# A change to a kernel

A Trainium2 kernel in raw Bass. Each change is traced through the code before it is run; then its result is given, and at the end why.

## The inputs

From the reference program:

~~~python
kernel_name = 'mk_conv_preact_d2_conv_nchw256_23fb9d'
~~~

The reference program's inputs, by name, type and shape:

~~~text
x: float32 [16, 256, 64, 64]
L0_conv_base_kernel: float32 [8, 32, 32, 3, 3]
L0_conv_ap_w1: float32 [64, 256]
L0_conv_ap_b1: float32 [64]
L0_conv_ap_w2: float32 [8, 64]
L0_conv_ap_b2: float32 [8]
L0_conv_meta_w1: float32 [64, 256]
L0_conv_meta_b1: float32 [64]
L0_conv_meta_w2: float32 [256, 64]
L0_conv_meta_b2: float32 [256]
L1_conv_Wq: float32 [256, 256]
L1_conv_bq: float32 [256]
L1_conv_Wkv: float32 [512, 256]
L1_conv_bkv: float32 [512]
L1_conv_Wproj: float32 [256, 256]
L1_conv_bproj: float32 [256]
L1_conv_dwc_w: float32 [32, 1, 5, 5]
L1_conv_dwc_b: float32 [32]
L1_conv_scale_param: float32 [1, 1, 256]
~~~

## The kernel

This version passes the check below. Parts that the changes do not touch are left out, as marked.

~~~python
import concourse.bass as bass
from concourse import mybir
from contextlib import ExitStack
def conv_then_focused_attention(
    nc: bass.Bass,
    x: bass.AP,
    conv_w: bass.AP,
    mlp_w1: bass.AP,
    mlp_b1: bass.AP,
    mlp_w2: bass.AP,
    mlp_b2: bass.AP,
    wqkv: bass.AP,
# ... lines 13 to 20 left out
):
# ... lines 22 to 26 left out
    B, C, N = x.shape
    P = 128
    HALVES = C // P
    IMG = 64
    UNIT = 512
    NU = N // UNIT
    TPU = UNIT // P
    NT = N // P
    HD = 32
    HEADS = C // HD
# ... lines 37 to 39 left out
    NS = IMG // STRIP
    SROWS, SCOLS = STRIP + 2, IMG + 2
    PROWS = SROWS // 2
    NPARTS = 2 * HALVES * NS
# ... lines 44 to 53 left out
    with ctx:
# ... lines 55 to 60 left out
        X = sb("X", [P, HALVES, N])
        XHL = sb("XHL", [P, 2, HALVES, N], f16)
        V = sb("V", [P, HD, 2, NT * HEADS], f16)
        FM = V[:, :, :, :].rearrange("p c a n -> p (c a n)").bitcast(f32).rearrange("p (c n) -> p c n", c=HD)
        TP = sb("TP", [P, HD, 3, 2, P], f16)
# ... lines 66 to 72 left out
        KB = sb("KB", [P, HALVES, TAPS, HD])
# ... lines 74 to 84 left out
        S = WK[:, 0:SN].bitcast(f16).rearrange("p (g a r c) -> p g a r c", g=2, a=2, r=SROWS)
# ... lines 86 to 88 left out
        XN = sb("XN", [P, 2, PROWS * IMG])
        ROT = XN[:, 0, :].rearrange("p (h t o) -> p h t o", h=HALVES, t=TAPS)
        RTMP = XN[:, 1, :].rearrange("p (h t o) -> p h t o", h=HALVES, t=TAPS)
        O = sb("O", [P, 2, 2 * C])
        OT = sb("OT", [P, 2, HALVES, UNIT], f16)
        Y = sb("Y", [P, HALVES, UNIT])
        TR = sb("TR", [P, UNIT])
# ... lines 96 to 98 left out
        DWB = sb("DWB", [P, HD])
        CK = sb("CK", [P, 2])
        XX = sb("XX", [P, 2, TAPS])
        ST = sb("ST", [P, HALVES, NU, 6])
# ... lines 103 to 105 left out
        PR = sb("PR", [P, 9, HALVES])
        SC0, BI0, SC1, BI1, MODA, STDN, CBN, STDC, CBC = (PR[:, i, :] for i in range(9))
# ... lines 108 to 116 left out
        Z = sb("Z", [P, 2, HEADS])
# ... lines 118 to 121 left out
        (m_b, m_bv, m_db, s_t, m_t, a_w, inv_a, inv_a2, den_eps, a_v, v_fac, a_t, fm_fac, a_o, a_p, out_fac,
         a_r, conv_fac, v_bound, spare) = (col(4 + i) for i in range(20))
        F = [pb("F0"), pb("F1")]
        VAB = ctx.enter_context(nc.psum_tensor("VAB", [P, 2, 512], f32))
# ... lines 126 to 131 stand in the diff
        x_in = sem("x_in")
        y_out = [sem("y_out0"), sem("y_out1")]
        set_dve = sem("set_dve")
        set_act = sem("set_act")
# ... lines 136 to 148 left out
        norm_rdy = sem("norm_rdy")
# ... lines 150 to 154 left out
        xn_rdy, h_rdy, l_rdy = sem("xn_rdy"), sem("h_rdy"), sem("l_rdy")
        border = sem("border")
        conv_full, x1_rdy = sem("conv_full"), sem("x1_rdy")
# ... lines 158 to 162 left out
        state_full, state_rdy = sem("state_full"), sem("state_rdy")
        dw_full, fm_rdy = sem("dw_full"), sem("fm_rdy")
        qt_rdy, attn_full, o_rdy = sem("qt_rdy"), sem("attn_full"), sem("o_rdy")
        ot_full, oh_rdy, ol_rdy = sem("ot_full"), sem("oh_rdy"), sem("ol_rdy")
# ... lines 167 to 173 stand in the diff
        block = ctx.enter_context(nc.Block())
        VF = V[:, :, :, :].rearrange("p c a n -> p (c a n)").bitcast(f32)
        wq32 = VF[:, 0:1536].rearrange("p (h n) -> p h n", h=HALVES)
        bq32 = VF[:, 1536:2304]
# ... lines 178 to 184 left out
        CH2 = HD // 2
        TS = XHL[:, :, :, :].rearrange("p a h n -> p (a h n)").bitcast(f32)[:, 0:CH2 * 3 * P].rearrange(
            "p (c k n) -> p c k n", c=CH2, k=3)
        REVS = CH2 * 3 * P // 512
        REV = XN[:, 1, 0:P]
        TPM = TP[:, :, :, :, :].rearrange("p c k a n -> p (c k) a n")
        def strip_rows(s, p):
            lo, hi = PROWS * p, PROWS * (p + 1)
            if s == 0 and p == 0:
                lo = 1
            if s == NS - 1 and p == 1:
                hi -= 1
            return lo, hi, STRIP * s - 1 + lo
        def alive(u):
            return lambda d: 0 <= 2 * u + d < PAIRS
        def always(d):
            return True
        def carry(eng):
            eng.sem_inc(carried, 1)
        @block.sync
        def _(sp):
# ... lines 206 to 221 left out
            def load(c, u):
                sp.dma_start(X[:, :, bass.ds(u * UNIT, UNIT)],
                             xv[bass.ds(c, 1), :, :, bass.ds(u * UNIT, UNIT)].rearrange("b p h n -> p (b h) n")
                             ).then_inc(x_in, 16)
            def store(b, u):
                for h in range(HALVES):
                    sp.wait_ge(y_rdy, (b * NU + u) * HALVES + h + 1 + Y_CR)
                    sp.dma_start(ov[bass.ds(b, 1), :, h, bass.ds(u * UNIT, UNIT)].rearrange("b p n -> p (b n)"),
                                 Y[:, h, :]).then_inc(y_out[h], 16)
            def load_next(c, u):
                sp.wait_ge(xn_rdy, (c - 1) * 2 * NPARTS + NPARTS + HALVES * (u + 1))
                load(c, u)
            with sp.Fori(0, NU) as u:
                load(0, u)
            for rnd in range(2):
                if rnd == 1:
                    sp.wait_ge(rev_full, REVS)
                for rin in range(2):
                    for rout in range(2):
                        for k in range(3):
                            dy = 2 * (k - 1) + rin - rout + 3
                            src = bass.AP(dw_rows.tensor, (rnd * CH2 * 7 + dy) * P,
                                          [[1, IMG], [7 * P, CH2], [1, IMG]])
                            sp.dma_start(TS[IMG * rin:IMG * (rin + 1), :, k, IMG * rout:IMG * (rout + 1)],
                                         src).then_inc(taps_in, 16)
# ... lines 247 to 255 left out
            for h in range(HALVES):
                sp.wait_ge(y_out[h], 16 * (B * NU + OUT_CR))
        @block.gpsimd
        def _(pool):
# ... lines 260 to 278 left out
            pool.sem_inc(l_rdy, L_CR)
            pool.wait_ge(ready, 1)
            def low(n, dst, hi, src):
                pool.wait_ge(xn_rdy, n + 1)
                pool.wait_ge(h_rdy, n + 1)
                carry(pool)
                g.tensor_tensor(dst, src, hi, ALU.subtract).then_inc(l_rdy, 1)
            def conv_inputs(c, first):
                if not first:
                    pool.wait_ge(cube_used, (c - 1) * 2 * PAIRS + PAIRS + USED_CR)
                    carry(pool)
                for h in range(HALVES):
                    for s in range(NS):
                        i = h * NS + s
                        gi = c * HALVES * NS + i
                        if not first or i >= 2:
                            pool.wait_ge(conv_full, 2 * gi - 2)
                            carry(pool)
# ... lines 297 to 304 left out
                        for p in range(2):
                            lo, hi, _ = strip_rows(s, p)
                            low(c * 2 * NPARTS + 2 * i + p, buf[:, 1, lo:hi, 1:SCOLS - 1],
                                buf[:, 0, lo:hi, 1:SCOLS - 1],
                                XN[:, p, 0:(hi - lo) * IMG].rearrange("p (r c) -> p r c", c=IMG))
            def attn_input(c, u, h):
                low(c * 2 * NPARTS + NPARTS + HALVES * u + h, XHL[:, 1, h, bass.ds(u * UNIT, UNIT)],
                    XHL[:, 0, h, bass.ds(u * UNIT, UNIT)], XN[:, h, 0:UNIT])
            def add_depthwise(b, u, p):
                m = b * PAIRS + 2 * u + p
                pool.wait_ge(z_rdy, 4 * m + 4)
                carry(pool)
                o = O[:, p, :].rearrange("p (t c e) -> p t c e", t=2, c=HD)
                fm = FM[:, :, bass.ds((u * TPU + 2 * p) * HEADS, 2 * HEADS)].rearrange("p c (t e) -> p t c e", t=2)
                g.tensor_tensor(o, o, fm, ALU.add).then_inc(o_rdy, 2)
            def residual(b, u, h):
                pool.wait_ge(y_rdy, (b * NU + u) * HALVES + h + Y_CR)
                carry(pool)
                g.tensor_tensor(TR[:, :], XHL[:, 0, h, bass.ds(u * UNIT, UNIT)],
                                XHL[:, 1, h, bass.ds(u * UNIT, UNIT)], ALU.add).then_inc(tr_rdy, 1)
            def batch(b, last):
                pool.wait_ge(attn_full, b * NT + AT_CR)
                carry(pool)
                g.memset(VT[:, :, :, :, P:P + 1], 1.0).then_inc(ones_rdy, 1)
                if not last:
# ... lines 330 to 341 stand in the diff
                with pool.Fori(3, NU + 1) as u:
                    step(u, True, True)
                for u in (NU + 1, NU + 2):
                    step(u, False, True)
            conv_inputs(0, True)
            with pool.Fori(0, NU) as u:
                for h in range(HALVES):
                    attn_input(0, u, h)
            with pool.Fori(0, B - 1) as b:
# ... lines 351 to 353 left out
        def _(dve):
# ... lines 355 to 366 left out
            for s, n in ((x1_rdy, X1_CR), (f_max, MAX_CR), (f_cube, CUBE_CR), (v_lo, VLO_CR), (o_rdy, O_CR),
                         (ol_rdy, OL_CR), (cube_used, USED_CR),
# ... lines 369 to 375 left out
            v.tensor_scalar(W_D, W_C, 1.0, None, ALU.add).then_inc(soft_rdy, 1)
            dve.wait_ge(soft_rdy, 2)
            setup(v.tensor_scalar(W_B, W_D, -1.0, None, ALU.add))
            setup(v.tensor_scalar(W_F, W_B, 0.0, None, ALU.is_equal))
            setup(v.tensor_tensor(W_B, W_B, W_F, ALU.add))
# ... lines 381 to 385 left out
            setup(v.tensor_tensor(W_B, W_B, W_F, ALU.add))
            setup(v.tensor_scalar(W_A, sc32, 0.0, None, ALU.max))
            setup(v.tensor_tensor(W_B, W_B, W_A, ALU.add))
# ... lines 389 to 393 left out
            for j in range(2):
                cs = slice(j * C, (j + 1) * C)
                setup(v.scalar_tensor_tensor(bq32[:, cs], bq32[:, cs], FOCUS_EPS, W_B, ALU.add, ALU.mult))
            for dst, src in ((S6[:, 0:1], wq32), (S6[:, 1:2], wq32[:, :, 2 * C:3 * C]), (S6[:, 3:4], wp32)):
                setup(v.tensor_reduce(dst, src, AX.XY, ALU.max, apply_absolute_value=True))
            setup(v.tensor_reduce(S6[:, 2:3], KB[:, :, :, :].rearrange("p h t o -> p (h t o)"), AX.X, ALU.max,
                                  apply_absolute_value=True))
            setup(v.tensor_reduce(m_b, bq32, AX.X, ALU.max, apply_absolute_value=True))
            setup(v.tensor_reduce(m_bv, bq32[:, 2 * C:3 * C], AX.X, ALU.max, apply_absolute_value=True))
            setup(v.tensor_reduce(m_db, DWB[:, :], AX.X, ALU.max, apply_absolute_value=True))
            setup(v.tensor_reduce(m_t, dt32, AX.X, ALU.max, apply_absolute_value=True))
# ... lines 405 to 447 left out
            for i in range(2 * REVS):
                dve.wait_ge(tp_act, i + 1)
                hi, lo = (TPM[:, 4 * i:4 * i + 4, j, :] for j in range(2))
# ... lines 451 to 457 left out
            def means(c, layer):
                dve.wait_ge(stats_rdy, (2 * c + layer + 1) * HALVES * NU)
# ... lines 460 to 464 left out
            def spreads(c, layer):
# ... lines 466 to 469 left out
                v.tensor_tensor(SPREAD, SPREAD, MV[:, :, 1], ALU.add).then_inc(spread_rdy, 1)
            def variance(c, layer):
                dve.wait_ge(spread_mm, 2 * c + layer + 1)
                v.tensor_scalar(VAR, SM[:, 2:4], GN_EPS, None, ALU.add).then_inc(var_rdy, 1)
            def scale_and_bias(c, layer):
                dve.wait_ge(root_rdy, 2 * c + layer + 1)
                link(c, v.reciprocal(STD, ROOT))
                link(c, v.tensor_tensor(STD, STD, VAR, ALU.mult))
                link(c, v.tensor_tensor(STD, STD, ROOT, ALU.add))
                link(c, v.tensor_scalar(STD, STD, 0.5, None, ALU.mult))
                link(c, v.reciprocal(RSTD, STD))
                sc, bi = (SC0, BI0) if layer == 0 else (SC1, BI1)
                link(c, v.tensor_scalar(sc, RSTD, XS, None, ALU.mult))
                if layer == 1:
                    link(c, v.tensor_scalar(STDN, STD, 1.0 / XS, None, ALU.mult))
                    link(c, v.tensor_tensor(CBN, MEAN, BP[:, :], ALU.add))
                else:
                    v.tensor_tensor(POOLED, DEV, RSTD, ALU.mult).then_inc(pooled_rdy, 1)
                v.scalar_tensor_tensor(bi, MEAN, -1.0, sc, ALU.mult, ALU.mult).then_inc(norm_rdy, 1)
            def hidden(c):
                dve.wait_ge(hid_mm, c + 1)
                link(c, v.tensor_tensor(HID[:, 2:3], SM[:, 4:5], B1[:, :], ALU.add))
                for k in range(2):
                    r = slice(64 * k, 64 * k + 64)
                    v.tensor_scalar(HID[r, k:k + 1], HID[r, 2:3], 0.0, None, ALU.max).then_inc(hid_rdy, 1)
            def heads(c):
                dve.wait_ge(z_mm, c + 1)
                v.tensor_tensor(ZB[:, 0:2, :], SM[:, 8:12].rearrange("p (h k) -> p k h", k=2), B2[:, :, :],
                                ALU.add).then_inc(zb_rdy, 1)
            def rotation(c):
# ... lines 500 to 505 left out
                for k in range(2):
                    for h in range(HALVES):
                        s = SIN[:, 0, h:h + 1] if k == 0 else SIN[:, 2, h:h + 1]
                        link(c, v.scalar_tensor_tensor(TT[:, k, h, :], XX[:, 1 - k, :], s, TT[:, k, h, :],
                                                       ALU.mult, ALU.add))
# ... lines 511 to 513 left out
                link(c, v.tensor_tensor(TW[:, 1], TW[:, 0], TW[:, 2], ALU.add))
                link(c, v.tensor_scalar(TW[:, 1], TW[:, 1], -1.0, 1.0, ALU.mult, ALU.add))
# ... lines 516 to 518 left out
                for j in range(TAPS):
                    cj = COEF[:, j, :].rearrange("p (h t) -> p h t", h=HALVES).unsqueeze(3).broadcast_to(
                        [P, HALVES, TAPS, HD])
                    kj = KB[:, :, j, :].unsqueeze(2).broadcast_to([P, HALVES, TAPS, HD])
                    link(c, v.tensor_tensor(ROT if j == 0 else RTMP, cj, kj, ALU.mult))
                    if j:
                        link(c, v.tensor_tensor(ROT, ROT, RTMP, ALU.add))
# ... lines 526 to 530 left out
            def x_stats(c, u):
                for h in range(HALVES):
                    v.bn_stats(ST[:, h, bass.ds(u, 1), :].rearrange("p u s -> p (u s)"),
                               X[:, h, bass.ds(u * UNIT, UNIT)]).then_inc(stats_rdy, 1)
            def conv_steps(c, first):
                if not first:
                    dve.wait_ge(cube_used, (c - 1) * 2 * PAIRS + PAIRS + USED_CR)
                def high(i):
# ... lines 539 to 541 left out
                    for p in range(2):
                        n = c * 2 * NPARTS + 2 * i + p
                        lo, hi, _ = strip_rows(s, p)
                        dve.wait_ge(xn_rdy, n + 1)
                        v.tensor_copy(S[:, i % 2, 0, lo:hi, 1:SCOLS - 1],
                                      XN[:, p, 0:(hi - lo) * IMG].rearrange("p (r c) -> p r c", c=IMG)
                                      ).then_inc(h_rdy, 1)
                def evacuate(i):
                    h, s = divmod(i, NS)
                    for q in range(2):
                        n = c * CHUNKS + 2 * i + q
                        tok = slice((2 * s + q) * UNIT, (2 * s + q + 1) * UNIT)
                        dve.wait_ge(conv_full, n + 1)
                        v.scalar_tensor_tensor(X[:, h, tok], VA[q][:, :], MODA[:, h:h + 1], X[:, h, tok],
                                               ALU.mult, ALU.add).then_inc(x1_rdy, 1)
                        dve.wait_ge(x1_rdy, n + 1 + X1_CR)
                        v.bn_stats(ST[:, h, 2 * s + q, :], X[:, h, tok]).then_inc(stats_rdy, 1)
# ... lines 559 to 561 left out
                    evacuate(i - 1)
                evacuate(HALVES * NS - 1)
            def attn_input(c, u, h, first):
                n = c * 2 * NPARTS + NPARTS + HALVES * u + h
# ... lines 566 to 577 stand in the diff
                v.tensor_tensor(K0[:, p, :].rearrange("p (t n) -> p t n", t=2),
                                F[p][:, :].rearrange("p (t n) -> p t n", t=2), fl, ALU.max).then_inc(f_max, 1)
            def cube(n, p):
                dve.wait_ge(f_sq, 2 * (n + 1))
# ... lines 582 to 595 left out
            def low_v(b, u, p):
                m = b * PAIRS + 2 * u + p
                dve.wait_ge(v_hi, m + 1)
                dve.wait_ge(v_true, m + 1)
                for t in range(2):
                    dst = bass.ds((u * TPU + 2 * p + t) * HEADS, HEADS)
                    last = v.scalar_tensor_tensor(
                        V[:, :, 1, dst], VA[p][:, t * C:(t + 1) * C].rearrange("p (c h) -> p c h", c=HD), v_fac,
                        V[:, :, 0, dst], ALU.mult, ALU.subtract)
# ... lines 605 to 616 stand in the diff
                v.tensor_copy(PR[:, 7:9, :], PR[:, 5:7, :]).then_inc(kept, 1)
            def state(b):
                dve.wait_ge(state_full, b + 1)
                for h in range(HALVES):
# ... lines 621 to 626 left out
            def denominators(b, u, p):
# ... lines 628 to 631 left out
                den = bass.AP(av.tensor, av.offset, [list(av.ap[0]), [512, 2], [KVC + P, HALVES], [1, HPH]])
                eps = NORM[:, 2 * p:2 * p + 2].unsqueeze(2).unsqueeze(3).broadcast_to([P, 2, HALVES, HPH])
                v.tensor_tensor(zh, den, eps, ALU.add).then_inc(z_rdy, 1)
# ... lines 635 to 638 left out
            def quotients(b, u, p):
                m = b * PAIRS + 2 * u + p
                dve.wait_ge(z_rdy, 4 * m + 2)
                for t in range(2):
                    v.tensor_tensor(O[:, p, t * C:(t + 1) * C].rearrange("p (c h f) -> p h c f", c=HD, h=HALVES),
                                    VA[t][:, HPH:HPH + C].rearrange("p (h c f) -> p h c f", h=HALVES, c=HD),
                                    zh[:, t].unsqueeze(2).broadcast_to([P, HALVES, HD, HPH]), ALU.mult
                                    ).then_inc(z_rdy, 1)
            def finish(b, u, h):
                e = (b * NU + u) * HALVES + h
                dve.wait_ge(y_act, e + 1 + YA_CR)
                dve.wait_ge(tr_rdy, e + 1)
                v.scalar_tensor_tensor(Y[:, h, :], TR[:, :], STDC[:, h:h + 1], Y[:, h, :], ALU.mult,
                                       ALU.add).then_inc(y_rdy, 1)
            def low_out(b, u, p):
                m = b * PAIRS + 2 * u + p
                dve.wait_ge(oh_rdy, m + 1)
                hi, lo = (OT[:, i, :, 2 * P * p:2 * P * (p + 1)] for i in range(2))
                v.scalar_tensor_tensor(lo, T[1][:, :].rearrange("p (h n) -> p h n", h=HALVES), a_o, hi, ALU.mult,
                                       ALU.subtract).then_inc(ol_rdy, 1)
            def step_q(b, u, p, live, nxt):
                n = b * 2 * PAIRS + PAIRS + 2 * u + p
                if live(p):
# ... lines 662 to 671 stand in the diff
                    cube(n, p)
                if live(p - 2):
                    inverses(b, u - 1, p)
                if live(p - 2):
                    quotients(b, u - 1, p)
                if nxt:
                    attn_input(b + 1, u - 3, p, False)
            def batch(b, last):
                keep(b)
                for p in range(2):
                    step_kv(b, 0, p, p > 0)
                if not last:
                    dve.wait_ge(x_in, 16 * NU * (b + 2))
                    carry(dve)
                with dve.Fori(1, 5) as u:
                    for p in range(2):
                        step_kv(b, u, p, True)
                        if not last:
# ... lines 690 to 696 stand in the diff
                for u in range(5, NU):
                    for p in range(2):
                        step_kv(b, u, p, True)
                        if not last:
# ... lines 701 to 704 left out
                low_v(b, NU - 1, 1)
                state(b)
                if not last:
                    dve.wait_ge(l_rdy, (b + 1) * 2 * NPARTS + L_CR)
# ... lines 709 to 711 left out
                small = iter((lambda: spreads(b + 1, 1), lambda: variance(b + 1, 1),
                              lambda: scale_and_bias(b + 1, 1), lambda: None))
                for u in range(2):
                    for p in range(2):
                        step_q(b, u, p, alive(u), False)
                        if not last:
                            next(small)()
# ... lines 719 to 727 stand in the diff
                for u in range(NU, NU + 3):
                    for p in range(2):
                        step_q(b, u, p, alive(u), not last)
            dve.wait_ge(x_in, 16 * NU)
            with dve.Fori(0, NU) as u:
                x_stats(0, u)
            steps[1] = 0
            for stage in (means, spreads, variance, scale_and_bias):
                stage(0, 0)
            hidden(0)
            heads(0)
            rotation(0)
            conv_steps(0, True)
# ... lines 741 to 747 stand in the diff
            with dve.Fori(0, B - 1) as b:
                batch(b, False)
            batch(B - 1, True)
        @block.scalar
        def _(act):
# ... lines 753 to 758 left out
            for s, n in ((f_six, SIX_CR), (fm_rdy, FM_CR), (y_act, YA_CR)):
                act.sem_inc(s, n)
            for i in range(2 * REVS):
                act.wait_ge(rev_full, i + 1)
                a.activation(TPM[:, 4 * i:4 * i + 4, 0, :], F[i % 2][:, :].rearrange("p (m n) -> p m n", m=4),
                             ACT.Copy, scale=a_t).then_inc(tp_act, 1)
# ... lines 765 to 767 left out
            def squash(c):
                act.wait_ge(zb_rdy, c + 1)
                a.activation(ZB[:, 2, :], ZB[:, 0, :], ACT.Tanh).then_inc(squash_rdy, 1)
                a.activation(ZB[:, 3, :], ZB[:, 1, :], ACT.Sigmoid)
                act.wait_ge(squash_rdy, c + 1)
                a.activation(SIN[:, 0, :], ZB[:, 2, :], ACT.Sin, scale=QUARTER_PI).then_inc(trig_rdy, 1)
                a.activation(SIN[:, 1, :], ZB[:, 2, :], ACT.Sin, scale=QUARTER_PI, bias=CK[:, 0:1]
                             ).then_inc(trig_rdy, 1)
            def kernel_block(c, q):
                act.wait_ge(rot_rdy, c + 1)
                r = slice(32 * q, 32 * q + 32)
                a.copy(BD[r, 0, :, :, r], ROT[r]).then_inc(bd_hi, 1)
            def conv_input(c, h, s, p):
                n = c * 2 * NPARTS + 2 * (h * NS + s) + p
                lo, hi, row = strip_rows(s, p)
                act.wait_ge(l_rdy, n + 1)
                a.activation(XN[:, p, 0:(hi - lo) * IMG],
                             X[:, h, row * IMG:(row + hi - lo) * IMG], ACT.Identity,
                             scale=SC0[:, h:h + 1], bias=BI0[:, h:h + 1]).then_inc(xn_rdy, 1)
            def first_conv_inputs(c):
                act.wait_ge(norm_rdy, 2 * c + 1)
# ... lines 789 to 791 left out
            def conv_inputs(c):
                for h in range(HALVES):
                    for s in range(NS):
# ... lines 795 to 800 stand in the diff
                act.wait_ge(f_six, 2 * n + 2)
                for t in range(2):
                    ts = slice(t * C, (t + 1) * C)
                    a.activation(K2[:, p, ts], K0[:, p, ts], ACT.Square, scale=inv_a,
                                 accum_out=S2[:, 2 * p + t:2 * p + t + 1]).then_inc(f_sq, 1)
            def sixths(n, p):
                act.wait_ge(f_cube, n + 1 + CUBE_CR)
                for t in range(2):
                    a.activation(K2[:, p, t * C:(t + 1) * C], K3[:, p, t * C:(t + 1) * C], ACT.Square, scale=inv_a,
                                 accum_out=S6[:, 2 * p + t:2 * p + t + 1]).then_inc(f_six, 1)
            def norms(n, p, factor):
                cs = slice(2 * p, 2 * p + 2)
                act.wait_ge(f_ratio, 2 * (n + 1))
# ... lines 814 to 822 stand in the diff
                                        VA[p][:, t * C:(t + 1) * C].rearrange("p (c h) -> p c h", c=HD),
                                        ACT.Copy, scale=v_fac)
                last.then_inc(v_hi, 1)
                act.wait_ge(cube_used, n + 1)
                for t in range(2):
                    last = a.activation(
                        VT[:, p, t, :, 0:P].rearrange("p h (c f) -> p h c f", c=HD),
                        VA[p][:, t * C:(t + 1) * C].rearrange("p (c h f) -> p h c f", c=HD, h=HALVES),
                        ACT.Copy, scale=inv_a)
                last.then_inc(v_true, 1)
                sixths(n, p)
# ... lines 834 to 843 stand in the diff
                act.wait_ge(cube_used, b * 2 * PAIRS + PAIRS + 2 * u + p + 1 + USED_CR)
                a.copy(QT[:, p, :, :], T[0][:, :].rearrange("p (h n) -> p h n", h=HALVES)).then_inc(qt_rdy, 1)
            def output(b, u, h):
                e = (b * NU + u) * HALVES + h
                act.wait_ge(y_full, e + 1)
                act.wait_ge(y_out[h], 16 * (b * NU + u + OUT_CR))
                a.activation(Y[:, h, :], (PP, SM)[h][:, :], ACT.Identity, scale=out_fac, bias=CBC[:, h:h + 1]
                             ).then_inc(y_act, 1)
            def high_out(b, u, p):
                act.wait_ge(ot_full, b * PAIRS + 2 * u + p + 1)
# ... lines 854 to 860 stand in the diff
                if live(p - 4):
                    high_out(b, u - 2, p)
                if live(p):
                    squares(n, p)
                if live(p - 1):
# ... lines 866 to 871 stand in the diff
                    output(b, u - 2, 0)
            def batch(b, last):
                for p in range(2):
                    step_kv(b, 0, p, p > 0)
                with act.Fori(1, 5) as u:
                    for p in range(2):
                        step_kv(b, u, p, True)
                for u in range(5, NU):
                    for p in range(2):
# ... lines 881 to 906 stand in the diff
                kernel_block(0, q)
# ... lines 908 to 913 stand in the diff
        @block.tensor
        def _(pe):
            t_ = nc.tensor
            def group_mean(c, layer):
                pe.wait_ge(mean_rdy, 2 * c + layer + 1)
                t_.matmul(SM[:, 0:2], GM[:, :], DEV, start=True, stop=True).then_inc(mean_mm, 1)
            def group_spread(c, layer):
                pe.wait_ge(spread_rdy, 2 * c + layer + 1)
                t_.matmul(SM[:, 2:4], GM[:, :], SPREAD, start=True, stop=True).then_inc(spread_mm, 1)
            def hidden(c):
                pe.wait_ge(pooled_rdy, c + 1)
                for h in range(HALVES):
                    last = t_.matmul(SM[:, 4:5], W1[:, h, :], POOLED[:, h:h + 1], start=(h == 0), stop=(h == 1))
                last.then_inc(hid_mm, 1)
            def heads(c):
                pe.wait_ge(hid_rdy, 2 * (c + 1))
                for h in range(HALVES):
                    o = 8 + 2 * h
                    last = t_.matmul(SM[:, o:o + 2], W2[:, h * P:(h + 1) * P], HID[:, 0:2], start=True, stop=True)
                last.then_inc(z_mm, 1)
            PASSES = ((0, 0), (0, 1), (1, 0))
            def convolution(c):
                with pe.Fori(0, HALVES) as h:
                    for s in range(NS):
                        i = h * NS + s
                        pe.wait_ge(h_rdy, c * 2 * NPARTS + 2 * i + 2)
                        pe.wait_ge(l_rdy, c * 2 * NPARTS + 2 * i + 2 + L_CR)
                        pe.wait_ge(border, 3 * (c * HALVES * NS + i + 1))
                        for q in range(2):
                            pe.wait_ge(x1_rdy, c * CHUNKS + 2 * i + q + 1)
                            k = 0
                            for wa, xa in PASSES:
                                for t in range(TAPS):
                                    y0 = 8 * q + t // 3
                                    last = t_.matmul(VA[q][:, :], BD[:, wa, bass.ds(h, 1), t, :].rearrange(
# ... lines 949 to 952 left out
            def project(b, u, p, banks):
                for bank, c0 in banks:
                    for t in range(2):
                        at = bass.ds(u * UNIT + (2 * p + t) * P, P)
                        o = bank[p][:, t * C:(t + 1) * C]
                        k = 0
                        for h, xa in ((0, 0), (1, 0), (0, 1), (1, 1)):
                            for wa in (0, 1) if xa == 0 else (0,):
                                t_.matmul(o, XHL[:, xa, h, at], WQ[:, wa, h, c0:c0 + C], start=(k == 0), stop=False)
                                k += 1
                        last = t_.matmul(o, ONES[:, :], BQ[:, c0:c0 + C], start=False, stop=True)
                    last.then_inc(f_full if bank is F else v_full, 1)
            def accumulate_state(b, u, p):
# ... lines 966 to 968 left out
                for t in range(2):
                    for h in range(HALVES):
                        last = t_.matmul(T[h][:, 0:P + 1], K3[:, p, t * C + h * P:t * C + (h + 1) * P],
                                         VT[:, p, t, h, 0:P + 1], start=False, stop=False)
                last.then_inc(cube_used, 1)
            def step_kv(b, u, p, started):
                pe.wait_ge(f_max, b * 2 * PAIRS + 2 * u + p + 1)
                pe.wait_ge(v_lo, b * PAIRS + 2 * u + p + 1)
                pe.wait_ge(h_rdy, b * 2 * NPARTS + NPARTS + HALVES * (u + 1))
                pe.wait_ge(l_rdy, b * 2 * NPARTS + NPARTS + HALVES * (u + 1) + L_CR)
                project(b, u, p, ((F, C), (VA, 2 * C)))
                if started:
                    accumulate_state(b, u - 1 + p, 1 - p)
# ... lines 982 to 993 stand in the diff
            def transpose_q(b, u, p):
                n = b * 2 * PAIRS + PAIRS + 2 * u + p
                pe.wait_ge(f_cube, n + 1 + CUBE_CR)
                pe.wait_ge(qt_rdy, b * PAIRS + 2 * u + p + QT_CR)
                for h in range(HALVES):
                    for t in range(2):
                        last = t_.transpose(T[0][:, (2 * h + t) * P:(2 * h + t + 1) * P],
                                            K3[:, p, t * C + h * P:t * C + (h + 1) * P], ID[:, :])
                last.then_inc(cube_used, 1)
            def attention(b, u, p):
                pe.wait_ge(qt_rdy, b * PAIRS + 2 * u + p + 1 + QT_CR)
                pe.wait_ge(o_rdy, 2 * (b * PAIRS + 2 * u + p) + O_CR)
                for t in range(2):
                    for h in range(HALVES):
                        last = t_.matmul(VA[t][:, h * KVC:(h + 1) * KVC], QT[:, p, h, t * P:(t + 1) * P],
                                         KVS[:, h, :], start=True, stop=True)
                    last.then_inc(attn_full, 1)
            def transpose_o(b, u, p):
                pe.wait_ge(o_rdy, b * NT + u * TPU + 2 * p + 2 + O_CR)
                pe.wait_ge(ol_rdy, b * PAIRS + 2 * u + p + OL_CR)
                for h in range(HALVES):
                    for t in range(2):
                        last = t_.transpose(T[1][:, (2 * h + t) * P:(2 * h + t + 1) * P],
                                            O[:, p, t * C + h * P:t * C + (h + 1) * P], ID[:, :])
                last.then_inc(ot_full, 1)
            def output(b, u, h):
                pe.wait_ge(ol_rdy, b * PAIRS + 2 * (u + 1) + OL_CR)
                pe.wait_ge(y_act, (b * NU + u) * HALVES + h + 1)
                k = 0
                for kk in range(HALVES):
                    for wa, xa in PASSES:
                        last = t_.matmul((PP, SM)[h][:, :], WP[:, wa, kk, h * P:(h + 1) * P], OT[:, xa, kk, :],
# ... lines 1026 to 1028 left out
            def step_q(b, u, p, live):
                if live(p):
                    pe.wait_ge(f_max, b * 2 * PAIRS + PAIRS + 2 * u + p + 1)
                    project(b, u, p, ((F, 0),))
                if live(p - 1):
                    transpose_q(b, u - 1 + p, 1 - p)
                if live(p - 2):
                    attention(b, u - 1, p)
                if p == 1 and live(-4):
                    for h in range(HALVES):
                        output(b, u - 2, h)
                if live(p - 3):
                    transpose_o(b, u - 2 + p, 1 - p)
            def batch(b, last):
                pe.wait_ge(ol_rdy, b * PAIRS + OL_CR)
# ... lines 1044 to 1058 stand in the diff
                        if not last and 2 * u + p in small:
                            small[2 * u + p]()
                accumulate_state(b, NU - 1, 1)
                for h in range(HALVES):
                    fin = t_.matmul(T[h][:, 0:P + 2], ONES[0:32, :], ZEROS, start=False, stop=True)
                fin.then_inc(state_full, 1)
                pe.wait_ge(v_lo, PAIRS * (b + 1) + VLO_CR)
                pe.wait_ge(f_max, b * 2 * PAIRS + PAIRS + MAX_CR)
                carry(pe)
                depthwise(b)
                if not last:
                    pe.wait_ge(bd_lo, 4 * (b + 2))
                    carry(pe)
                    convolution(b + 1)
                    pe.wait_ge(x1_rdy, CHUNKS * (b + 2) + X1_CR)
                pe.wait_ge(fm_rdy, HD * (b + 1) + FM_CR)
                pe.wait_ge(state_rdy, 4 * HPH * (b + 1))
                for u in range(2):
                    for p in range(2):
                        step_q(b, u, p, alive(u))
                        if not last and u == 0:
                            (group_mean, group_spread)[p](b + 1, 1)
                with pe.Fori(2, NU) as u:
                    for p in range(2):
                        step_q(b, u, p, always)
                for u in (NU, NU + 1):
                    for p in range(2):
                        step_q(b, u, p, alive(u))
            pe.wait_ge(ready, 1)
            pe.wait_ge(set_pool, 8)
            tsm = XHL[:, :, :, :].rearrange("p a h n -> p (a h n)").bitcast(f32)
            for i in range(2 * REVS):
# ... lines 1091 to 1094 left out
                t_.matmul(F[i % 2][:, :], REV, tsm[:, 512 * j:512 * j + 512], start=True, stop=True
# ... lines 1096 to 1098 left out
            hidden(0)
            heads(0)
# ... lines 1101 to 1105 left out
            with pe.Fori(0, B - 1) as b:
                batch(b, False)
            batch(B - 1, True)
def kernel(x, L0_conv_base_kernel, L0_conv_ap_w1, L0_conv_ap_b1, L0_conv_ap_w2, L0_conv_ap_b2, L0_conv_meta_w1,
# ... lines 1110 to 1115 left out
    B, C, H, W = x.shape
    G, HD = L0_conv_base_kernel.shape[0:2]
    order = np.arange(C).reshape(G, HD).T.reshape(-1)
    wkv, bkv = np.asarray(L1_conv_Wkv), np.asarray(L1_conv_bkv)
    taps = np.asarray(L1_conv_dwc_w).reshape(HD, 5, 5)
    arrays = {
        "x": np.asarray(x).reshape(B, C, H * W),
        "conv_w": np.asarray(L0_conv_base_kernel).transpose(0, 2, 3, 4, 1).reshape(C, 9, HD),
        "mlp_w1": np.concatenate([np.asarray(L0_conv_ap_w1), np.asarray(L0_conv_meta_w1)], 0).T,
        "mlp_b1": np.concatenate([np.asarray(L0_conv_ap_b1), np.asarray(L0_conv_meta_b1)]).reshape(-1, 1),
        "mlp_w2": np.concatenate([np.repeat(np.asarray(L0_conv_ap_w2).T, HD, axis=1),
                                  np.asarray(L0_conv_meta_w2).T], 0),
        "mlp_b2": np.concatenate([np.repeat(np.asarray(L0_conv_ap_b2), HD), np.asarray(L0_conv_meta_b2)]
# ... lines 1129 to 1136 left out
        "dw_b": np.asarray(L1_conv_dwc_b).reshape(1, HD),
# ... lines 1138 to 1145 left out
~~~

## The check

Each version is built for the chip and then run in the instruction-level simulator with its race detector on. The run must end, and the outputs must be finite and agree with the reference within bounds. A version can fail by a data race, a semaphore race, a deadlock, NaN or inf, wrong values, a read of memory that it has not written, or a refusal by the build. The simulator fills memory that was never written with NaN and refuses most reads of bytes that still belong to an earlier tile.

## Change 1, to the kernel above

~~~diff
--- before.py
+++ after.py
@@ -126,6 +126,7 @@
         VA = [VAB[:, 0, :], VAB[:, 1, :]]
         T = [pb("T0"), pb("T1")]
         PP = pb("PP")
+        DW = [F[0], F[1], VA[0], VA[1]]
         SM = pb("SM")
         w_in = sem("w_in")
         taps_in = sem("taps_in")
@@ -167,7 +168,7 @@
         y_full, y_act, y_rdy = sem("y_full"), sem("y_act"), sem("y_rdy")
         tr_rdy, kept = sem("tr_rdy"), sem("kept")
         L_CR, X1_CR, MAX_CR, CUBE_CR, USED_CR, SIX_CR = 2, 2, 2, 2, 2, 4
-        VLO_CR, FM_CR, O_CR, OL_CR, YA_CR = 2, 2, 2, 2, 2
+        VLO_CR, FM_CR, O_CR, OL_CR, YA_CR = 2, 4, 2, 2, 2
         Y_CR, AT_CR, OUT_CR, QT_CR = 1, 1, 1, 1
         N_W = 12
         N_CHAIN = 59
@@ -330,12 +331,13 @@
                     conv_inputs(b + 1, False)
                 def step(u, add, rest):
                     for p in range(2):
-                        if rest:
-                            residual(b, u - 3, p)
+                        if rest and not (isinstance(u, int) and u == NU + 2 and p == 1):
+                            residual(b, u - 3 + p, 1 - p)
                         if add:
                             add_depthwise(b, u - 1, p)
                         if rest and not last:
                             attn_input(b + 1, u - 3, p)
+                residual(b, 0, 0)
                 pool.wait_ge(fm_rdy, HD * (b + 1) + FM_CR)
                 for u in (1, 2):
                     step(u, True, False)
@@ -566,12 +568,8 @@
                 if not first:
                     dve.wait_ge(tr_rdy, ((c - 1) * NU + u) * HALVES + h + 1)
                     dve.wait_ge(f_full, (c - 1) * 2 * PAIRS + PAIRS + 2 * (u + 1))
-                dve.wait_ge(l_rdy, n + 1)
-                src = X[:, h, bass.ds(u * UNIT, UNIT)]
-                v.tensor_scalar(XHL[:, 0, h, bass.ds(u * UNIT, UNIT)], src, SC1[:, h:h + 1], BI1[:, h:h + 1],
-                                ALU.mult, ALU.add).then_inc(h_rdy, 1)
-                v.tensor_scalar(XN[:, h, 0:UNIT], src, SC1[:, h:h + 1], BI1[:, h:h + 1], ALU.mult, ALU.add
-                                ).then_inc(xn_rdy, 1)
+                dve.wait_ge(xn_rdy, n + 1)
+                v.tensor_copy(XHL[:, 0, h, bass.ds(u * UNIT, UNIT)], XN[:, h, 0:UNIT]).then_inc(h_rdy, 1)
             def floor_max(n, p):
                 dve.wait_ge(f_full, n + 1)
                 fl = FL[:, :].unsqueeze(1).broadcast_to([P, 2, C])
@@ -605,12 +603,11 @@
                 last.then_inc(v_lo, 1)
             def step_kv(b, u, p, started):
                 n = b * 2 * PAIRS + 2 * u + p
+                floor_max(n, p)
                 if started:
                     ratio(n - 1, 1 - p, S2, S6)
-                floor_max(n, p)
-                if started:
+                    low_v(b, u - 1 + p, 1 - p)
                     scale_k(n - 1, 1 - p)
-                    low_v(b, u - 1 + p, 1 - p)
                 cube(n, p)
             def keep(b):
                 dve.wait_ge(y_rdy, b * NU * HALVES + Y_CR)
@@ -662,10 +659,10 @@
                     floor_max(n, p)
                 if live(p - 1):
                     ratio(n - 1, 1 - p, S6, S2)
+                if live(-6):
+                    finish(b, u - 3, p)
                 if live(p - 4):
                     low_out(b, u - 2, p)
-                if live(-6):
-                    finish(b, u - 3, p)
                 if live(p - 2):
                     denominators(b, u - 1, p)
                 if live(p):
@@ -690,7 +687,7 @@
                             x_stats(b + 1, 2 * (u - 1) + p)
                 steps[1] = 0
                 small = iter((lambda: spreads(b + 1, 0), lambda: variance(b + 1, 0),
-                              lambda: (scale_and_bias(b + 1, 0)), lambda: hidden(b + 1), lambda: heads(b + 1),
+                              lambda: scale_and_bias(b + 1, 0), lambda: hidden(b + 1), lambda: heads(b + 1),
                               lambda: None))
                 if not last:
                     means(b + 1, 0)
@@ -719,9 +716,6 @@
                 assert last or steps[1] == N_CHAIN, steps
                 for p in range(2):
                     step_q(b, 2, p, alive(2), False)
-                if not last:
-                    dve.wait_ge(norm_rdy, 2 * (b + 1) + 2)
-                    carry(dve)
                 with dve.Fori(3, NU) as u:
                     for p in range(2):
                         step_q(b, u, p, always, not last)
@@ -741,7 +735,6 @@
             for stage in (means, spreads, variance, scale_and_bias):
                 stage(0, 1)
             assert steps[1] == N_CHAIN, steps
-            dve.wait_ge(norm_rdy, 2)
             with dve.Fori(0, NU) as u:
                 for h in range(HALVES):
                     attn_input(0, u, h, True)
@@ -795,6 +788,10 @@
                         for p in range(2):
                             if h or s:
                                 conv_input(c, h, s, p)
+            def attn_input(c, u, h):
+                act.wait_ge(l_rdy, c * 2 * NPARTS + NPARTS + HALVES * u + h + 1)
+                a.activation(XN[:, h, 0:UNIT], X[:, h, bass.ds(u * UNIT, UNIT)], ACT.Identity,
+                             scale=SC1[:, h:h + 1], bias=BI1[:, h:h + 1]).then_inc(xn_rdy, 1)
             def squares(n, p):
                 act.wait_ge(f_max, n + 1 + MAX_CR)
                 act.wait_ge(f_cube, n + 1)
@@ -814,9 +811,9 @@
                 a.activation(NORM[:, cs], RATIO[:, 0, cs], ACT.Sqrt, scale=factor).then_inc(f_root, 1)
             def step_kv(b, u, p, started):
                 n, m = b * 2 * PAIRS + 2 * u + p, b * PAIRS + 2 * u + p
+                squares(n, p)
                 if started:
                     norms(n - 1, 1 - p, inv_a2)
-                squares(n, p)
                 act.wait_ge(v_full, m + 1)
                 for t in range(2):
                     last = a.activation(V[:, :, 0, bass.ds((u * TPU + 2 * p + t) * HEADS, HEADS)],
@@ -834,10 +831,10 @@
             def depthwise(b, last):
                 for c in range(HD):
                     act.wait_ge(dw_full, b * HD + c + 1)
-                    a.activation(FM[:, c, :], F[c % 2][:, 0:NT * HEADS], ACT.Identity, scale=fm_fac,
+                    a.activation(FM[:, c, :], DW[c % 4][:, 0:NT * HEADS], ACT.Identity, scale=fm_fac,
                                  bias=DWB[:, c:c + 1]).then_inc(fm_rdy, 1)
-                    if not last and c in (19, 21, 23, 25):
-                        kernel_block(b + 1, (c - 19) // 2)
+                    if not last and c in (24, 25, 26, 27):
+                        kernel_block(b + 1, c - 24)
                     if not last and c == 30:
                         first_conv_inputs(b + 1)
             def transposed_q(b, u, p):
@@ -854,7 +851,7 @@
                 a.activation(OT[:, 0, :, 2 * P * p:2 * P * (p + 1)],
                              T[1][:, :].rearrange("p (h n) -> p h n", h=HALVES), ACT.Copy, scale=a_o
                              ).then_inc(oh_rdy, 1)
-            def step_q(b, u, p, live):
+            def step_q(b, u, p, live, nxt):
                 n = b * 2 * PAIRS + PAIRS + 2 * u + p
                 if p == 0 and live(-6):
                     output(b, u - 3, 1)
@@ -866,6 +863,8 @@
                     norms(n - 1, 1 - p, den_eps)
                 if live(p - 1):
                     transposed_q(b, u - 1 + p, 1 - p)
+                if nxt:
+                    attn_input(b + 1, u - 3, p)
                 if live(p):
                     sixths(n, p)
                 if p == 1 and live(-4):
@@ -881,26 +880,28 @@
                         step_kv(b, u, p, True)
                         if not last and 2 * u + p == 11:
                             root(2 * (b + 1))
-                        if not last and 2 * u + p == 14:
-                            squash(b + 1)
                 norms(b * 2 * PAIRS + PAIRS - 1, 1, inv_a2)
+                if not last:
+                    squash(b + 1)
                 depthwise(b, last)
                 if not last:
                     conv_inputs(b + 1)
                 act.wait_ge(kept, b + 1)
                 for u in range(2):
                     for p in range(2):
-                        step_q(b, u, p, alive(u))
+                        step_q(b, u, p, alive(u), False)
                         if not last and 2 * u + p == 1:
                             root(2 * (b + 1) + 1)
                 for p in range(2):
-                    step_q(b, 2, p, alive(2))
+                    step_q(b, 2, p, alive(2), False)
+                if not last:
+                    act.wait_ge(norm_rdy, 2 * (b + 1) + 2)
                 with act.Fori(3, NU) as u:
                     for p in range(2):
-                        step_q(b, u, p, always)
+                        step_q(b, u, p, always, not last)
                 for u in range(NU, NU + 3):
                     for p in range(2):
-                        step_q(b, u, p, alive(u))
+                        step_q(b, u, p, alive(u), not last)
             root(0)
             squash(0)
             for q in range(4):
@@ -908,6 +909,10 @@
             first_conv_inputs(0)
             conv_inputs(0)
             root(1)
+            act.wait_ge(norm_rdy, 2)
+            with act.Fori(0, NU) as u:
+                for h in range(HALVES):
+                    attn_input(0, u, h)
             with act.Fori(0, B - 1) as b:
                 batch(b, False)
             batch(B - 1, True)
@@ -982,12 +987,13 @@
             def depthwise(b):
                 for c in range(HD):
                     pe.wait_ge(fm_rdy, b * HD + c + 1)
+                    bank = DW[c % 4]
                     k = 0
                     for d in (1, 0, 2):
                         lo, hi = max(0, 1 - d) * HEADS, (NT - max(0, d - 1)) * HEADS
                         for ta, va in PASSES:
                             sh = (d - 1) * HEADS
-                            last = t_.matmul(F[c % 2][:, lo:hi], TP[:, c, d, ta, :], V[:, c, va, lo + sh:hi + sh],
+                            last = t_.matmul(bank[:, lo:hi], TP[:, c, d, ta, :], V[:, c, va, lo + sh:hi + sh],
                                              start=(k == 0), stop=(k == 8))
                             k += 1
                     last.then_inc(dw_full, 1)
@@ -1044,15 +1050,15 @@
                 pe.wait_ge(qt_rdy, b * PAIRS + QT_CR)
                 for h in range(HALVES):
                     t_.matmul(T[h][:, 0:P + 2], ONES[0:32, :], ZEROS, start=True, stop=False)
+                step_kv(b, 0, 0, False)
                 pe.wait_ge(ones_rdy, b + 1)
                 carry(pe)
-                for p in range(2):
-                    step_kv(b, 0, p, p > 0)
+                step_kv(b, 0, 1, True)
                 with pe.Fori(1, 5) as u:
                     for p in range(2):
                         step_kv(b, u, p, True)
                 small = {10: lambda: group_mean(b + 1, 0), 11: lambda: group_spread(b + 1, 0),
-                         12: lambda: hidden(b + 1), 13: lambda: heads(b + 1)}
+                         13: lambda: hidden(b + 1), 14: lambda: heads(b + 1)}
                 for u in range(5, NU):
                     for p in range(2):
                         step_kv(b, u, p, True)
~~~

### Trace

1. The hunks in order.
- New alias `DW = [F[0], F[1], VA[0], VA[1]]`: four PSUM banks.
- `FM_CR` goes from 2 to 4 (`fm_rdy`).
- Pool: `residual` shifted half a step earlier, with a first `residual(b, 0, 0)` (`TR`, `tr_rdy`, `y_rdy`).
- DVE `attn_input`: now copies `XN` to `XHL` hi; no longer increments `xn_rdy`.
- DVE `step_kv`: `floor_max` first, `low_v` before `scale_k`.
- DVE `step_q`: `finish` before `low_out`.
- DVE: the waits on `norm_rdy` are removed.
- ACT: new `attn_input` writes `XN` and increments `xn_rdy`.
- ACT `step_kv`: `squares` before `norms`. ACT `depthwise`: reads `DW[c % 4]`; kernel blocks at c 24 to 27. `squash` moves after the last `norms`.
- PE `depthwise`: writes `DW[c % 4]`. PE `batch`: first `step_kv` ahead of `ones_rdy`; `hidden` and `heads` at 13 and 14.

2. Shapes: `UNIT = 512`, `IMG = 64`, so N = 4096, NU = 8, NT = 32, HEADS = 8. A depthwise output is `NT * HEADS` = 256 fp32 columns, 1 KiB, inside one 2 KiB bank. No shape trouble.

3. Pool residual count. `residual(b, 0, 0)`, then u = 3 gives (0,1), (1,0); u = 4 gives (1,1), (2,0); u = 8 gives (5,1), (6,0); u = 9 gives (6,1), (7,0); u = 10 gives (7,1), and p = 1 is skipped by `u == NU + 2 and p == 1`. Inside the Fori u is no int, so nothing is skipped. All 16 are emitted in order of e. Each waits `y_rdy` at e + 1, that is, `finish` e-1 done, so `TR` is free.

4. Could pool and DVE now lock? Pool at (u,1) waits for `finish(u-3, 1)`, in DVE step (u,1). That needs `tr_rdy` of residual (u-3,1), issued at pool (u,0) before its `add_depthwise`, and `y_act` of `output(b, u - 3, 1)`, first in ACT step (u,0). DVE reaches step (u,1) after its `attn_input(b + 1, u - 3, 0)`, which needs `tr_rdy` of (u-3,0) from pool (u-1,1) and `xn_rdy` from ACT (u,0). Every edge points to earlier work; no cycle.

5. Moved `attn_input`. ACT waits `l_rdy` at n+1; with credit 2 that means low n-2 is complete. Low n-2 itself waited `h_rdy` n-1, so both readers of `XN[:, h]` are finished. NPARTS is even, so slot equals parity of n. DVE waits `xn_rdy` n+1 before copying, pool waits `xn_rdy` and `h_rdy`. `norm_rdy` is now waited on ACT, `2 * (b + 1) + 2` before the Fori from 3, which covers SC1 and BI1, and the evacuated X precedes those statistics on DVE. `load_next` waits `xn_rdy`, now signalled after X's only remaining attention reader. The increments of `xn_rdy` all come from one engine. The units agree too: ACT, DVE and pool all run u-3 for u = 3 to 10.

6. `XHL` hi is still overwritten only after `tr_rdy` and `f_full` for that unit; both waits remain. ACT Identity with [P,1] scale and bias from SBUF to SBUF is a form already used in `conv_input`.

7. The kv reorder. `squares(n)` waits `f_max` for n, given by `floor_max(n)`, now first on DVE. `ratio(n-1)` needs `sixths(n-1)`, the end of the previous ACT step. `norms(n-1)` needs that ratio; `scale_k(n-1)` follows. `low_v` needs `v_hi` and `v_true` of n-1, both from the previous ACT step. No circle.

8. Small matmuls. DVE calls spreads, variance, scale_and_bias, hidden, heads from an iterator; its call lines are partly left out. With one call a step from 10, pooled comes after step 12, PE hidden after 13, DVE hidden after 13, PE heads after 14, DVE heads after 14, squash after the loop. Consistent order. Rotation is first needed by `kernel_block` at c = 24, after squash.

9. PE first `step_kv(b, 0, 0, False)` does not accumulate, so VT's ones column is not read before `ones_rdy`. `step_kv(b, 0, 1, True)` reads it after the wait.

10. Depthwise ring. PE waits `fm_rdy` at b*32 + c + 1; with credit 4 ACT has finished c-4. For c = 4, FM(0) is done and F[0] is free. On entry, `v_lo` at `PAIRS * (b + 1) + VLO_CR` means every `low_v` is done, and each had waited `v_hi` and `v_true`, so VA is free of DVE and ACT; `f_max` frees F. Entry is safe.

11. Exit of the ring: who uses VA next? The last trips are c = 28 on F[0], 29 on F[1], 30 on VA[0], 31 on VA[1]. In a batch that is not last, PE then runs `pe.wait_ge(bd_lo, 4 * (b + 2))` and `convolution(b + 1)`, whose matmuls write `VA[q][:, :]`. The wait `pe.wait_ge(fm_rdy, HD * (b + 1) + FM_CR)` comes only after the convolution. Formerly depthwise held only F, so that placement was enough; does anything else order ACT's reads of VA before the convolution?

12. Take i = 0. PE waits `h_rdy`, `l_rdy`, `border`, then `x1_rdy` at `c * CHUNKS + 2 * i + q + 1`. With credit 2 the last means evacuations of the previous convolution: long met. `h_rdy` and `l_rdy` for strip 0 depend on `xn_rdy` of strip 0. `conv_inputs` skips that strip (`if h or s`), so it is made by `first_conv_inputs(b + 1)`, called at `c == 30`, after FM(30) and before FM(31). Hence q = 0 on VA[0] follows FM(30) by ACT's FIFO, but q = 1 on VA[1] has no such edge to FM(31).

13. Other candidates. `bd_lo` follows `kernel_block` of c = 27, so at most FM(27). PE's own wait at c = 31 proves FM(27). Strip 1 lies behind FM(31) but gates only i = 1. The lines that set `border`, and the body of `first_conv_inputs`, are left out; as `first_conv_inputs` is called before FM(31) in ACT's stream, its contents cannot follow FM(31). What precedes `border` cannot be seen, but no printed wait ties it to `fm_rdy`.

14. So ACT's `a.activation(FM[:, 31, :], DW[3][:, 0:256] ...)` reads VA[1] while PE may write it with the first convolution matmul of q = 1. The Trainium skill's PSUM page says engines on one bank and quadrant must be held apart by semaphores, and that the chip does not arbitrate. In timing, 27 matmuls of q = 0 probably give ACT room to finish, so values may come out right, but no semaphore makes the order.

15. Weighing: steps 3 to 9 close. The single finding is the unordered PE write after ACT read of VA[1], in every batch but the last, present on each schedule as a missing edge. Deadlock and wrong values are less likely. The forecast is a data race on that PSUM bank; the residual doubt is the unprinted border lines.

Verdict before the run: it fails with a data race (chance of passing: 17 in 100).

### Result

The version failed with a data race.

~~~text
PsumBankConflict: PSUM bank conflict (core 0): PE WRITE(VAB) and the earlier Activation READ(VAB) both use PSUM bank 3, partitions 0-31, and nothing orders them: the earlier instruction is Activation instruction #255 and engine PE is only synchronized with Activation instructions through #254.
Prior Instruction I-4256 : ACT Activation wait:S[dw_full]>=R[Activation_tmp_4253] out=[dt.float32@V_set+7936:[[8192, 128], [1, 256]]] in=[dt.float32@VAB_set+512:[[1024, 128], [1, 256]], dt.float32@DWB_set+31:[[32, 128], [1, 1]], dt.float32@SCAL_set+16:[[24, 128], [1, 1]], 0] func=ActivationFunctionType.Identity  update:S[fm_rdy]++1
Current Instruction I-6814 :  PE Matmult wait:S[x1_rdy]>=R[PE_tmp_6811] out=[dt.float32@VAB_set+512:[[1024, 128], [1, 512]]] in=[dt.float16@WK_set+528:[[6144, 128], [66, 8], [1, 64]], dt.float16@BD_set:R[PE_tmp_6680][[4608, 128], [1, 128]]] start_tensor_calc=True stop_tensor_calc=False tile_size=(128, 128) tile_position=(0, 0) 
~~~

## Trying a fix

Steps 11 to 14 found this fault: Activation #255 is `FM(31)` reading `VAB` at 512, `VA[1]`; the PE write is the q = 1 convolution matmul, ordered only through #254. PE must wait for all `fm_rdy` before `convolution(b + 1)`, covering the whole ring.

~~~diff
--- before.py
+++ after.py
@@ -1073,4 +1073,5 @@
                 carry(pe)
                 depthwise(b)
+                pe.wait_ge(fm_rdy, HD * (b + 1) + FM_CR)
                 if not last:
                     pe.wait_ge(bd_lo, 4 * (b + 2))
@@ -1078,5 +1079,4 @@
                     convolution(b + 1)
                     pe.wait_ge(x1_rdy, CHUNKS * (b + 2) + X1_CR)
-                pe.wait_ge(fm_rdy, HD * (b + 1) + FM_CR)
                 pe.wait_ge(state_rdy, 4 * HPH * (b + 1))
                 for u in range(2):
~~~

The moved wait counts all 32 reads plus the credit of 4, so every ring bank is free before the convolution. `FM(31)` needs only `dw_full` and the earlier `first_conv_inputs`, which likely needs nothing from this convolution, so no cycle appears. Later uses of F and VA keep the same order. The next `fm_rdy` increments need later depthwise work by PE, so they follow the wait. A second race hidden by the first remains the main risk. Chance of passing: 82 in 100.

The patched version passed the check.

The run confirms that the moved wait closes the reported race and that nothing deadlocks; the patched version was not run on a chip. The patch cures the fault and keeps the four-bank ring. It gives up the possible overlap of the last depthwise read with the q = 0 matmuls of strip 0, which write the other bank. The guess made for the fix about the left-out body of `first_conv_inputs` was marked as likely, and the pass agrees with it.

## Why change 1 failed

The rule is in the Trainium skill's PSUM page: engines on one bank and quadrant must be kept apart. Before the change the depthwise outputs used F alone and the convolution wrote VA, so a wait placed after the convolution, ahead of the next writes of F, was enough.

On a chip nothing arbitrates; an overlap would raise `PSUM_COLLISION`. The 27 matmuls of q = 0 make it unlikely in time, but no semaphore forbids it (not run).

The trace in hindsight. The forecast made before the first run was right. Steps 11 and 12 decided it, and both hold. The result settles the doubt in step 13 over the left-out `border` lines: nothing there ordered the pair. The body of `first_conv_inputs` was unprinted too, but its call place sufficed. The patched version passed, so no second fault that the check can see lay behind the first.

Step 15's "in every batch but the last, present on each schedule as a missing edge" holds for VA[1].

To carry over. When a ring of PSUM banks is widened with banks that another phase uses, check for each shared bank that the ring's last read of it is ordered before that phase's first write of it, by a wait of its own or through other waits.
